# Order of the context and gate-logit matmuls in the third stage's front, and of the modulation steps on the scalar engine

A Trainium2 kernel in raw Bass, reviewed for correctness before it was run.

## The reference

~~~python
import numpy as np
import jax
import jax.numpy as jnp
def _softmax(x, axis=-1):
    return jax.nn.softmax(x, axis=axis)
def _gelu(x):
    return jax.nn.gelu(x, approximate=True)
def _silu(x):
    return jax.nn.silu(x)
def _sigmoid(x):
    return jax.nn.sigmoid(x)
def _layernorm(x, axis=-1, eps=1e-05):
    m = jnp.mean(x, axis=axis, keepdims=True)
    v = jnp.var(x, axis=axis, keepdims=True)
    return (x - m) / jnp.sqrt(v + eps)
def _scatter_add(tgt, idx, src, axis=0):
    return tgt.at[idx].add(src)
def _segment_sum(src, seg, n):
    return jax.ops.segment_sum(src, seg, n)
kernel_name = 'mk_cond_resid_d4_seqx_r2_ed1a04'
def setup_inputs(seed: int=0):
    np.random.seed(seed)
    _w = jnp.asarray
    def _rec_inputs():
        import jax
        import jax.numpy as jnp
        _rk = jax.random.key(seed)
        x = -0.0003929 + 0.9999 * jax.random.normal(jax.random.fold_in(_rk, 1), (2, 2048, 512), jnp.float32)
        _lenS = 2048 - jax.random.randint(jax.random.fold_in(_rk, 7), (2,), 0, max(1, 2048 // 4) + 1, jnp.int32)
        _lenS2 = 2048 - jax.random.randint(jax.random.fold_in(_rk, 8), (2,), 0, max(1, 2048 // 4) + 1, jnp.int32)
        itok_B_0_2 = jax.random.randint(jax.random.fold_in(_rk, 11), (2,), 0, 3, jnp.int32)
        condB_zX = jax.random.uniform(jax.random.fold_in(_rk, 12), (2,), jnp.float32, 0.0, 0.983423)
        condB_zY = jax.random.uniform(jax.random.fold_in(_rk, 13), (2,), jnp.float32, 0.0, 0.979075)
        condB_zR = jax.random.uniform(jax.random.fold_in(_rk, 14), (2,), jnp.float32, 0.0, 0.9968)
        itok_B_0_6 = jax.random.randint(jax.random.fold_in(_rk, 15), (2,), 0, 7, jnp.int32)
        condB_tauraws = -5.74692 + 0.777674 * jax.random.normal(jax.random.fold_in(_rk, 16), (2,), jnp.float32)
        cond_256 = -0.000235209 + 0.019331 * jax.random.normal(jax.random.fold_in(_rk, 17), (2, 128), jnp.float32)
        condB_bn2 = jnp.zeros((2,), jnp.float32)
        cond_1024 = -4.10585e-05 + 0.0199478 * jax.random.normal(jax.random.fold_in(_rk, 19), (2, 512), jnp.float32)
        return (x, itok_B_0_2, condB_zX, condB_zY, condB_zR, itok_B_0_6, condB_tauraws, cond_256, condB_bn2, cond_1024)
    x, itok_B_0_2, condB_zX, condB_zY, condB_zR, itok_B_0_6, condB_tauraws, cond_256, condB_bn2, cond_1024 = _rec_inputs()
    def _L0_cond_setup():
        import jax, jax.numpy as jnp
        import numpy as np
        NEG_INF = -1e+30
        key = jax.random.key(seed)
        k1, k2, k3, k4, k5 = jax.random.split(key, 5)
        B, S, D, A = (16, 512, 512, 128)
        hidden = jax.random.normal(k1, (B, S, D), dtype=jnp.float32)
        W1 = jax.random.normal(k2, (D, A), dtype=jnp.float32) / np.sqrt(D)
        b1 = jax.random.normal(k3, (A,), dtype=jnp.float32) * 0.01
        v = jax.random.normal(k4, (A,), dtype=jnp.float32) / np.sqrt(A)
        prompt_type_ids = jax.random.randint(k5, (B,), 0, 3, dtype=jnp.int32)
        return {'hidden': hidden, 'W1': W1, 'b1': b1, 'v': v, 'prompt_type_ids': prompt_type_ids}
    _L0_cond_all = _L0_cond_setup()
    _L0_cond_in = {k: v for k, v in _L0_cond_all.items() if k in ('W1', 'b1', 'v')}
    del _L0_cond_all
    def _L1_cond_setup():
        import jax, jax.numpy as jnp
        import numpy as np
        key = jax.random.key(seed)
        k1, k2, k3, k4 = jax.random.split(key, 4)
        B, H, W = (64, 512, 512)
        return {'y': jax.random.uniform(k1, (B, H, W), dtype=jnp.float32), 'zX': jax.random.uniform(k2, (B, 1), dtype=jnp.float32), 'zY': jax.random.uniform(k3, (B, 1), dtype=jnp.float32), 'zR': jax.random.uniform(k4, (B, 1), dtype=jnp.float32), 'dx': 1, 'dy': 1}
    _L1_cond_all = _L1_cond_setup()
    _L1_cond_in = {k: v for k, v in _L1_cond_all.items() if k in ()}
    del _L1_cond_all
    def _L2_cond_setup():
        import jax, jax.numpy as jnp
        import numpy as np
        N_PROFILES = 8
        HIDDEN = 512
        BOTTLENECK = 128
        EPS = 1e-05
        key = jax.random.key(seed)
        ks = jax.random.split(key, 8)
        B, S, H, K, P = (16, 1024, HIDDEN, BOTTLENECK, N_PROFILES)
        down_w = jax.random.normal(ks[0], (P, H, K), dtype=jnp.float32) * (1.0 / np.sqrt(H))
        down_b = jax.random.normal(ks[1], (P, K), dtype=jnp.float32) * 0.01
        up_w = jax.random.normal(ks[2], (P, K, H), dtype=jnp.float32) * (1.0 / np.sqrt(K))
        up_b = jax.random.normal(ks[3], (P, H), dtype=jnp.float32) * 0.01
        ln_g = jnp.ones((P, H), dtype=jnp.float32)
        ln_b = jnp.zeros((P, H), dtype=jnp.float32)
        hidden = jax.random.normal(ks[4], (B, S, H), dtype=jnp.float32)
        profile_ids = jax.random.randint(ks[5], (B,), 0, P)
        return {'hidden': hidden, 'profile_ids': profile_ids, 'down_w': down_w, 'down_b': down_b, 'up_w': up_w, 'up_b': up_b, 'ln_g': ln_g, 'ln_b': ln_b}
    _L2_cond_all = _L2_cond_setup()
    _L2_cond_in = {k: v for k, v in _L2_cond_all.items() if k in ('down_w', 'down_b', 'up_w', 'up_b', 'ln_g', 'ln_b')}
    del _L2_cond_all
    def _L3_cond_setup():
        import jax, jax.numpy as jnp
        import numpy as np
        import math
        B, T, E, D = (4, 1024, 512, 4)
        def _tau_init(t):
            a = 0.1 ** (1.0 / max(t - 1, 1))
            tt = -math.log(max(a, 1e-10))
            return math.log(math.exp(tt) - 1 + 1e-10)
        def causal_ema(b, tau_raw):
            alpha = jnp.exp(-jax.nn.softplus(tau_raw)).astype(b.dtype)
            def step(h, bt):
                h = alpha * h + bt
                return (h, h)
            h0 = jnp.zeros((b.shape[0], b.shape[2]), b.dtype)
            _, hs = jax.lax.scan(step, h0, jnp.swapaxes(b, 0, 1))
            return jnp.swapaxes(hs, 0, 1)
        key = jax.random.key(seed)
        ks = jax.random.split(key, 10)
        s = 0.02
        return {'x': jax.random.normal(ks[0], (B, T, E), jnp.float32), 'tau_ctx': jnp.float32(_tau_init(max(T // 2, 4))), 'tau_raws': jnp.array([_tau_init(max(T // 2 ** i, 2)) for i in range(D)], jnp.float32), 'Wg': jax.random.normal(ks[1], (E, 2 * E), jnp.float32) * s, 'bg': jnp.full((E,), -0.5, jnp.float32), 'Wn1': jax.random.normal(ks[2], (E // 4, E), jnp.float32) * s, 'bn1': jnp.zeros((E // 4,), jnp.float32), 'Wn2': jax.random.normal(ks[3], (D, E // 4), jnp.float32) * s, 'bn2': jnp.zeros((D,), jnp.float32), 'blend': jax.random.normal(ks[4], (D, E), jnp.float32) * s, 'Wsoma': jax.random.normal(ks[5], (E, E), jnp.float32) * s, 'bsoma': jnp.zeros((E,), jnp.float32), 'Wtemp': jax.random.normal(ks[6], (E, E), jnp.float32) * s, 'btemp': jnp.zeros((E,), jnp.float32), 'Wout': jax.random.normal(ks[7], (E, E), jnp.float32) * s, 'gamma': jnp.ones((E,), jnp.float32), 'beta': jnp.zeros((E,), jnp.float32)}
    _L3_cond_all = _L3_cond_setup()
    _L3_cond_in = {k: v for k, v in _L3_cond_all.items() if k in ('tau_ctx', 'Wg', 'bg', 'Wn1', 'bn1', 'Wsoma', 'bsoma', 'Wtemp', 'btemp', 'Wout', 'gamma', 'beta')}
    del _L3_cond_all
    return {'x': x, 'itok_B_0_2': itok_B_0_2, 'condB_zX': condB_zX, 'condB_zY': condB_zY, 'condB_zR': condB_zR, 'itok_B_0_6': itok_B_0_6, 'condB_tauraws': condB_tauraws, 'cond_256': cond_256, 'condB_bn2': condB_bn2, 'cond_1024': cond_1024, 'L0_cond_W1': _L0_cond_in['W1'], 'L0_cond_b1': _L0_cond_in['b1'], 'L0_cond_v': _L0_cond_in['v'], 'L2_cond_down_w': _L2_cond_in['down_w'], 'L2_cond_down_b': _L2_cond_in['down_b'], 'L2_cond_up_w': _L2_cond_in['up_w'], 'L2_cond_up_b': _L2_cond_in['up_b'], 'L2_cond_ln_g': _L2_cond_in['ln_g'], 'L2_cond_ln_b': _L2_cond_in['ln_b'], 'L3_cond_tau_ctx': _L3_cond_in['tau_ctx'], 'L3_cond_Wg': _L3_cond_in['Wg'], 'L3_cond_bg': _L3_cond_in['bg'], 'L3_cond_Wn1': _L3_cond_in['Wn1'], 'L3_cond_bn1': _L3_cond_in['bn1'], 'L3_cond_Wsoma': _L3_cond_in['Wsoma'], 'L3_cond_bsoma': _L3_cond_in['bsoma'], 'L3_cond_Wtemp': _L3_cond_in['Wtemp'], 'L3_cond_btemp': _L3_cond_in['btemp'], 'L3_cond_Wout': _L3_cond_in['Wout'], 'L3_cond_gamma': _L3_cond_in['gamma'], 'L3_cond_beta': _L3_cond_in['beta']}
def reference(x, itok_B_0_2, condB_zX, condB_zY, condB_zR, itok_B_0_6, condB_tauraws, cond_256, condB_bn2, cond_1024, L0_cond_W1, L0_cond_b1, L0_cond_v, L2_cond_down_w, L2_cond_down_b, L2_cond_up_w, L2_cond_up_b, L2_cond_ln_g, L2_cond_ln_b, L3_cond_tau_ctx, L3_cond_Wg, L3_cond_bg, L3_cond_Wn1, L3_cond_bn1, L3_cond_Wsoma, L3_cond_bsoma, L3_cond_Wtemp, L3_cond_btemp, L3_cond_Wout, L3_cond_gamma, L3_cond_beta):
    import jax
    import jax.numpy as jnp
    def _L0_cond_ref(hidden, W1, b1, v, prompt_type_ids):
        import jax, jax.numpy as jnp
        import numpy as np
        NEG_INF = -1e+30
        B, S, D = hidden.shape
        attn_in = jnp.tanh(jnp.einsum('bsd,da->bsa', hidden, W1) + b1)
        scores = jnp.einsum('bsa,a->bs', attn_in, v)
        idx = jnp.arange(S)
        j = idx[:, None]
        l = idx[None, :]
        prefix_m = l <= j
        postfix_m = l >= j
        cloze_m = l != j
        pt = prompt_type_ids[:, None, None]
        mask = jnp.where(pt == 0, prefix_m[None], jnp.where(pt == 1, postfix_m[None], cloze_m[None]))
        masked_scores = jnp.where(mask, scores[:, None, :], NEG_INF)
        p = jax.nn.softmax(masked_scores, axis=-1)
        cnt = jnp.sum(mask, axis=-1).astype(hidden.dtype)
        pooled = jnp.einsum('bjl,bld->bjd', p, hidden) / cnt[..., None]
        return pooled
    def _L1_cond_ref(y, zX, zY, zR, dx, dy):
        import jax, jax.numpy as jnp
        import numpy as np
        yp_x = jnp.pad(y, ((0, 0), (0, 0), (1, 1)), mode='reflect')
        lap_x = (yp_x[:, :, :-2] - 2.0 * y + yp_x[:, :, 2:]) / (dx * dx)
        yp_y = jnp.pad(y, ((0, 0), (1, 1), (0, 0)), mode='reflect')
        lap_y = (yp_y[:, :-2, :] - 2.0 * y + yp_y[:, 2:, :]) / (dy * dy)
        du_dt = zX[:, :, None] * lap_x + zY[:, :, None] * lap_y + zR[:, :, None] * y * (1.0 - y)
        return du_dt
    def _L2_cond_ref(hidden, profile_ids, down_w, down_b, up_w, up_b, ln_g, ln_b):
        import jax, jax.numpy as jnp
        import numpy as np
        N_PROFILES = 8
        HIDDEN = 512
        BOTTLENECK = 128
        EPS = 1e-05
        Wd = down_w[profile_ids]
        bd = down_b[profile_ids][:, None]
        Wu = up_w[profile_ids]
        bu = up_b[profile_ids][:, None]
        g = ln_g[profile_ids][:, None]
        b = ln_b[profile_ids][:, None]
        z = jax.nn.relu(jnp.einsum('bsh,bhk->bsk', hidden, Wd) + bd)
        y = hidden + jnp.einsum('bsk,bkh->bsh', z, Wu) + bu
        mu = jnp.mean(y, axis=-1, keepdims=True)
        var = jnp.mean(jnp.square(y - mu), axis=-1, keepdims=True)
        return (y - mu) * jax.lax.rsqrt(var + EPS) * g + b
    def _L3_cond_ref(x, tau_ctx, tau_raws, Wg, bg, Wn1, bn1, Wn2, bn2, blend, Wsoma, bsoma, Wtemp, btemp, Wout, gamma, beta):
        import jax, jax.numpy as jnp
        import numpy as np
        import math
        B, T, E, D = (4, 1024, 512, 4)
        def _tau_init(t):
            a = 0.1 ** (1.0 / max(t - 1, 1))
            tt = -math.log(max(a, 1e-10))
            return math.log(math.exp(tt) - 1 + 1e-10)
        def causal_ema(b, tau_raw):
            alpha = jnp.exp(-jax.nn.softplus(tau_raw)).astype(b.dtype)
            def step(h, bt):
                h = alpha * h + bt
                return (h, h)
            h0 = jnp.zeros((b.shape[0], b.shape[2]), b.dtype)
            _, hs = jax.lax.scan(step, h0, jnp.swapaxes(b, 0, 1))
            return jnp.swapaxes(hs, 0, 1)
        ctx = causal_ema(x, tau_ctx)
        gate_in = jnp.concatenate([x, ctx], axis=-1)
        wg = jax.nn.sigmoid(jnp.einsum('btc,ec->bte', gate_in, Wg) + bg)
        gated = x * wg
        h1 = jax.nn.gelu(jnp.einsum('btc,hc->bth', x, Wn1) + bn1, approximate=False)
        mod = 0.5 + jax.nn.sigmoid(jnp.einsum('bth,dh->btd', h1, Wn2) + bn2)
        traces = jax.vmap(lambda tau, m: causal_ema(gated * m[..., None], tau))(tau_raws, jnp.moveaxis(mod, -1, 0))
        blend_w = jax.nn.softmax(blend, axis=0)
        temporal = jnp.einsum('dbtc,dc->btc', traces, blend_w)
        gate = jax.nn.sigmoid(jnp.einsum('btc,ec->bte', temporal, Wtemp) + btemp)
        soma = jax.nn.gelu(jnp.einsum('btc,ec->bte', x, Wsoma) + bsoma, approximate=False)
        out = jnp.einsum('btc,ec->bte', soma * gate, Wout)
        mu = out.mean(-1, keepdims=True)
        var = out.var(-1, keepdims=True)
        return (out - mu) / jnp.sqrt(var + 1e-05) * gamma + beta
    x = x + _L0_cond_ref(x, L0_cond_W1, L0_cond_b1, L0_cond_v, itok_B_0_2)
    x = x + _L1_cond_ref(x, condB_zX[:, None], condB_zY[:, None], condB_zR[:, None], 1, 1)
    x = x + _L2_cond_ref(x, itok_B_0_6, L2_cond_down_w, L2_cond_down_b, L2_cond_up_w, L2_cond_up_b, L2_cond_ln_g, L2_cond_ln_b)
    x = x + _L3_cond_ref(x, L3_cond_tau_ctx, condB_tauraws, L3_cond_Wg, L3_cond_bg, L3_cond_Wn1, L3_cond_bn1, cond_256, condB_bn2, cond_1024, L3_cond_Wsoma, L3_cond_bsoma, L3_cond_Wtemp, L3_cond_btemp, L3_cond_Wout, L3_cond_gamma, L3_cond_beta)
    return x
_drawn_inputs = setup_inputs
def setup_inputs(seed=0):
    import zlib
    import numpy as np
    out = dict(_drawn_inputs(seed))
    spreads = {'condB_bn2': (0.0, 2.0),
     'L2_cond_ln_g': (1.0, 0.2),
     'L2_cond_ln_b': (0.0, 0.1),
     'L3_cond_bg': (-0.5, 0.6),
     'L3_cond_bn1': (0.0, 2.0),
     'L3_cond_bsoma': (0.0, 0.1),
     'L3_cond_btemp': (0.0, 2.0),
     'L3_cond_gamma': (1.0, 0.2),
     'L3_cond_beta': (0.0, 0.1)}
    factors = {'condB_tauraws': 8.0,
     'cond_256': 4.781,
     'cond_1024': 21.748,
     'L0_cond_W1': 8.0,
     'L0_cond_b1': 200.0,
     'L0_cond_v': 8.0,
     'L2_cond_down_b': 3.479,
     'L3_cond_Wn1': 4.716}
    for name, (base, spread) in spreads.items():
        noise = np.random.default_rng([zlib.crc32(name.encode()), seed]).standard_normal(out[name].shape)
        drawn = base * np.exp(spread * noise) if base else spread * noise
        out[name] = jnp.asarray(drawn.astype(out[name].dtype))
    for name, factor in factors.items():
        out[name] = (out[name] * factor).astype(out[name].dtype)
    return out
~~~

## The kernel before

This version passed the check below.

Parts that the change does not touch are left out, as marked.

~~~python
import math
from contextlib import ExitStack
import concourse.bass as bass
from concourse import mybir
F32 = mybir.dt.float32
F32R = mybir.dt.float32r
I32 = mybir.dt.int32
ALU = mybir.AluOpType
ACT = mybir.ActivationFunctionType
AX = mybir.AxisListType
P = 128
B, T, E = 2, 2048, 512
A = 128
KE = E // P
NT = T // P
GT = 4
GN = GT * P
NG = NT // GT
GROUPS = B * NG
LAST = GROUPS - 1
NEG = -1e30
EPS = 1e-5
Q = 32
N_COEF = 16 * 4
N_PARAMS = 16 * 10
S_MASKS, S_ROWS, S_PARAMS = 34, 2, 13
POOL_N = 31
LAST_X1 = [GT + 1, 2 * GT + 1, 3 * GT + 1, NT]
LAG = 2 * GT
def build_program(nc, x, xT, ptype, zx, zy, zr, profile, tau_raws, wn2, bn2, blend, w1, b1, v,
# ... lines 31 to 33 left out
    with ctx:
        def sb(name, shape, dt=F32, stack=ctx):
            return stack.enter_context(nc.sbuf_tensor(name, shape, dt))
        def sem(name):
            return ctx.enter_context(nc.semaphore(name))
        x2_dram = nc.dram_tensor("x2_scratch", (B * T, E), F32, kind="Internal").ap()
        rows_dram = nc.dram_tensor("rows_scratch", (B, 2, E), F32, kind="Internal").ap()
# ... lines 41 to 56 left out
        wn2_col = sb("wn2_col", [P, 2])
        wg_h = sb("wg_h", [P, 2 * KE, E], F32R)
        wg_l = sb("wg_l", [P, 2 * KE, E], F32R)
        wn1_h = sb("wn1_h", [P, KE, A], F32R)
        wn1_l = sb("wn1_l", [P, KE, A], F32R)
# ... lines 62 to 73 left out
        bank = [ctx.enter_context(nc.psum_tensor(f"bank{i}", [P, 512], F32)) for i in range(8)]
# ... lines 75 to 84 left out
        def load_adapter(sp, b, pid):
            one = bass.ds(pid, 1)
            sp.dma_start(dw[:, b], down_w[one].rearrange("o (k p) a -> p (o k) a", p=P)).then_inc(lw_in[b], 16)
            sp.dma_start(uw[:, b], up_w[one].rearrange("o a e -> (o a) e")).then_inc(lw_in[b], 16)
        NEG_HALF, EPSILON_4, EPSILON, ONE = (consts[:, i:i + 1] for i in range(4))
        col = lambda a: a.rearrange("(k p) -> p k", p=P)
        row = lambda a, n: a.rearrange("(o n) -> o n", o=1).broadcast_to([n, a.shape[0]])
# ... lines 92 to 97 left out
        with s2:
# ... lines 99 to 117 left out
            hb = sb2("hb", [P, 2, GN])
            mod = sb2("mod", [P, 2, GN])
            wide = sb2("wide", [P, KE, GN])
            wgb = sb2("wgb", [P, 2, GN])
# ... lines 122 to 140 left out
        x3T_mm = sem("x3T_mm")
        x3T_hi = sem("x3T_hi")
        x3T_lo = sem("x3T_lo")
        n1_mm = sem("n1_mm")
        n1_act = sem("n1_act")
        mod_mm = sem("mod_mm")
        mod_sig = sem("mod_sig")
        mod_half = sem("mod_half")
        pre_mm = sem("pre_mm")
        ctx_mm = sem("ctx_mm")
        ctx_scan = sem("ctx_scan")
        pre_add = sem("pre_add")
        ctx_kept = sem("ctx_kept")
# ... lines 154 to 181 left out
        rows2_set = sem("rows2_set")
        N1, PRE, CTX, MOD = 1, (5, 0, 2, 5), (6, 1, 3, 6), (7, 4)
        SOMA, DOWN, TEMP, OUT = (2, 3, 4, 7), 0, (3, 4, 7, 0), (3, 4, 7, 0)
        X2T = lambda q: (4, 7, 0, 1) if q else (0, 1, 2, 6)
        UP = lambda q: (1, 5, 6, 2) if q else (1, 2, 6, 0)
        X3T = UP
        ks = range(KE)
        SQRT_E = math.sqrt(E)
        s1 = ExitStack()
        with s1:
# ... lines 192 to 229 left out
            ZX, ZY, NEG_ZR, MID = 0, 1, 3, 4
# ... lines 231 to 245 left out
            HID = ((0, 1, 0, 1), (0, 0, 0, 0))
            SCORE = ((2, 3, 2, 3), (1, 2, 1, 2))
            COLS = 6
            G4, REP = (5, 0), (7, 0)
            TURNED = ((3, 4, 1, 2), (1, 2, 1, 2))
            POOLED, TIME = (3, 4), (5, 7)
# ... lines 252 to 303 left out
            with nc.Block() as block:
# ... lines 305 to 538 left out
                def _(act):
# ... lines 540 to 554 left out
                    def tanh(b, j):
                        n = NG * b + j
                        act.wait_ge(hid_mm, n + 1)
                        if n >= 2:
                            act.wait_ge(score_mm, n - 1)
                        act.activation(hid[:, j % 2], bank[HID[b][j]][:], ACT.Tanh, bias=b1_sb[:])\
                           .then_inc(hid_act, 1)
                    def weights(b, j):
# ... lines 563 to 602 left out
                    def squares(b, j):
                        n = NG * b + j
                        act.wait_ge(x1_done, NT * b + GT * (j + 1))
                        if n == 2:
                            act.wait_ge(x2_done, 1)
                        elif n > 2:
                            act.wait_ge(x2_out[j % 2], 16 * ((n - 2 + j % 2) // 2))
                        act.activation(sqb[:, j % 2], xb[:, b, part(j)], ACT.Square).then_inc(sq_act, 1)
                    def edge_high(b, j):
                        n = NG * b + j
                        act.wait_ge(edge_in[b][j], 16 * (3 if j in (0, NG - 1) else 2))
                        if n >= 2:
                            act.wait_ge(time_mm, GT * (n - 1))
                        act.activation(edge_hl[0:64, j % 2], edge[0:64], ACT.Copy, scale=coef[0:64, ZY, b:b + 1])\
                           .then_inc(edge_hi, 1)
                    def x2_evict(q):
                        if q > 1:
                            act.wait_ge(prod_lo, KE * (q - 1))
                        for k in ks:
                            act.wait_ge(x2T_mm, KE * q + k + 1)
                            act.activation(x2t(q)[:, k], bank[X2T(q)[k]][:], ACT.Copy).then_inc(x2T_ev, 1)
                    def relu(q):
                        act.wait_ge(down_mm, q + 1)
                        act.activation(z[:], bank[DOWN][:], ACT.Relu, bias=db_cols[:, q // NG:q // NG + 1])\
                           .then_inc(z_act, 1)
                    def ln_moments(q, c):
                        n = GT * q + c + 1
                        act.wait_ge(y_add, n)
                        act.activation(nmu_a[:, c:c + 1], sum_a[:, c:c + 1], ACT.Copy, scale=-1.0 / E)\
                           .then_inc(ln_nmu, 1)
                        act.wait_ge(ln_nmu, n)
                        act.activation(junk, y_t[:, c], ACT.Square, bias=nmu_a[:, c:c + 1],
                                       accum_out=ss_a[:, c:c + 1]).then_inc(ln_ss, 1)
                    def x3_evict(q):
                        for k in ks:
                            act.wait_ge(x3T_mm, KE * q + k + 1)
                            if q > 0:
                                act.wait_ge(prod, KE * (q - 1) + k + 1)
                            act.activation(x3f[:, k], bank[X3T(q)[k]][:], ACT.Identity,
                                           bias=shift_cols[:, q // NG, k:k + 1])
                            act.activation(xh[:, k], bank[X3T(q)[k]][:], ACT.Identity,
                                           bias=shift_cols[:, q // NG, k:k + 1]).then_inc(x3T_hi, 1)
                    def n1_gelu(g):
                        act.wait_ge(n1_mm, g + 1)
                        act.activation(nar[:], bank[N1][:], ACT.Gelu, bias=bias_n1[:]).then_inc(n1_act, 1)
                    def mod_sigmoid(g):
                        for d in range(2):
                            act.wait_ge(mod_mm, 2 * g + d + 1)
                            act.activation(mod[:, d], bank[MOD[d]][:], ACT.Tanh, bias=bias_n2[:, d:d + 1], scale=0.5)\
                               .then_inc(mod_sig, 1)
                    def add_half(g):
                        act.wait_ge(mod_sig, 2 * g + 2)
                        act.activation(mod[:], mod[:], ACT.Identity, bias=ONE, scale=0.5).then_inc(mod_half, 1)
                    def keep_ctx(g, k):
                        act.wait_ge(ctx_scan, KE * g + k + 1)
                        act.activation(carry[:, k, 0:1], hb[:, k % 2, GN - 1:GN], ACT.Copy).then_inc(ctx_kept, 1)
                    def sigmoid_gate(g, k):
                        act.wait_ge(pre_add, KE * g + k + 1)
                        act.activation(wgb[:, k % 2], wgb[:, k % 2], ACT.Tanh, bias=bias_g[:, k:k + 1],
                                       scale=0.5)\
                           .then_inc(wg_act, 1)
                    def keep_traces(g, k):
                        act.wait_ge(tr_scan, 2 * (KE * g + k + 1))
                        act.activation(carry[:, k, 1:3], tr[:, k % 2, :, GN - 1], ACT.Copy).then_inc(carried, 1)
                    def trace_hi(g, k):
                        act.wait_ge(blended, KE * g + k + 1)
                        if g > 0:
                            act.wait_ge(temp_mm, KE * g)
                        act.activation(th[:, k], tr[:, k % 2, 1], ACT.Copy).then_inc(t_hi, 1)
                    def soma_gelu(g, k):
                        act.wait_ge(soma_mm, KE * g + k + 1)
                        act.wait_ge(gated, KE * g + k + 1)
                        act.activation(soma[:, k], bank[SOMA[k]][:], ACT.Gelu,
                                       bias=bias_soma[:, k:k + 1]).then_inc(soma_act, 1)
                    def gate(g, k):
                        act.wait_ge(temp_mm, KE * g + k + 1)
                        act.activation(wide[:, k], bank[TEMP[k]][:], ACT.Tanh,
                                       bias=bias_temp[:, k:k + 1], scale=0.5).then_inc(gate_act, 1)
                    def product_hi(g, k):
                        act.wait_ge(prod, KE * g + k + 1)
                        act.activation(ph[:, k], wide[:, k], ACT.Copy).then_inc(prod_hi, 1)
                    def out_moments(g, c):
                        n = GT * g + c + 1
                        act.wait_ge(out_mm, n)
                        act.activation(hb[:, 1], bank[OUT[c]][:], ACT.Identity, accum_out=sum_o[:, c:c + 1])\
                           .then_inc(o_sum, 1)
                        act.wait_ge(o_sum, n)
                        act.activation(nmu_o[:, c:c + 1], sum_o[:, c:c + 1], ACT.Copy, scale=-1.0 / E)\
                           .then_inc(o_nmu, 1)
                        act.wait_ge(o_nmu, n)
                        act.activation(junk, bank[OUT[c]][:], ACT.Square, bias=nmu_o[:, c:c + 1],
                                       accum_out=ss_o[:, c:c + 1]).then_inc(o_ss, 1)
                    def wg_hi(i, hi, stage):
                        act.wait_ge(w_in[i], 16)
                        act.activation(hi, stage, ACT.Copy).then_inc(w_hi, 1)
                    def weight_hi(i, hi, stage):
                        act.wait_ge(w2_in[i], 16)
                        act.activation(hi, stage, ACT.Copy).then_inc(w2_hi, 1)
                    act.wait_ge(pool_const, 7)
                    for j in range(NG):
# ... lines 703 to 727 left out
                    tanh(1, 2)
                    wg_hi(0, wg_h[:, 0:KE], xt0[:])
                    squares(0, 0)
                    weights(1, 1)
                    tanh(1, 3)
                    edge_high(0, 0)
                    weights(1, 2)
                    wg_hi(1, wg_h[:, KE:], xr[:, 0])
                    squares(0, 1)
                    weights(1, 3)
                    block_exps(1)
                    edge_high(0, 1)
                    prob_exps(1)
                    wg_hi(2, wn1_h[:], xt0[:, :, 0:A])
                    sums_raw(1)
                    squares(0, 2)
                    sums_hi(1)
                    bw_evict(1, 0)
                    bw_evict(1, 1)
                    edge_high(0, 2)
                    bw_evict(1, 2)
                    bw_evict(1, 3)
                    probT_evict(1, 0)
                    probT_evict(1, 1)
                    squares(0, 3)
                    probT_evict(1, 2)
                    probT_evict(1, 3)
                    edge_high(0, 3)
                    squares(1, 0)
                    x2_evict(0)
                    edge_high(1, 0)
                    act.wait_ge(cols_in, 16 * 3 * B)
                    relu(0)
                    act.wait_ge(rows2_in, 16 * (1 + B))
                    act.activation(gamma_row[:], gamma_row[:], ACT.Copy, scale=SQRT_E).then_inc(rows2_set, 1)
                    act.activation(ln_g_row[:], ln_g_row[:], ACT.Copy, scale=SQRT_E).then_inc(rows2_set, 1)
                    squares(1, 1)
                    edge_high(1, 1)
                    for c in range(GT):
                        ln_moments(0, c)
                    squares(1, 2)
                    edge_high(1, 2)
                    squares(1, 3)
                    edge_high(1, 3)
                    act.wait_ge(params_set, S_PARAMS)
                    x3_evict(0)
                    act.wait_ge(x2_done, GROUPS)
                    weight_hi(0, ws_h[:], xt0[:])
                    weight_hi(1, wt_h[:], as_slot(prob[:]))
                    for g in range(GROUPS):
                        adapted = g < LAST
                        n1_gelu(g)
                        mod_sigmoid(g)
                        keep_ctx(g, 0)
                        sigmoid_gate(g, 0)
                        add_half(g)
                        keep_traces(g, 0)
                        keep_ctx(g, 1)
                        sigmoid_gate(g, 1)
                        trace_hi(g, 0)
                        keep_traces(g, 1)
                        if g == 0:
                            act.wait_ge(x2_out[0], 16 * (NG - 1))
                            act.wait_ge(x2_out[1], 16 * NG)
                            weight_hi(2, wo_h[:], xt0[:])
                        keep_ctx(g, 2)
                        sigmoid_gate(g, 2)
                        trace_hi(g, 1)
                        if adapted:
                            x2_evict(g + 1)
                        keep_traces(g, 2)
                        keep_ctx(g, 3)
                        sigmoid_gate(g, 3)
                        trace_hi(g, 2)
                        soma_gelu(g, 0)
                        soma_gelu(g, 1)
                        soma_gelu(g, 2)
                        if adapted:
                            relu(g + 1)
                        keep_traces(g, 3)
                        trace_hi(g, 3)
                        soma_gelu(g, 3)
                        if adapted:
                            for c in range(GT):
                                ln_moments(g + 1, c)
                        for k in ks:
                            gate(g, k)
                            if k:
                                product_hi(g, k - 1)
                        product_hi(g, KE - 1)
                        if adapted:
                            x3_evict(g + 1)
                        for c in range(GT):
                            out_moments(g, c)
                @block.tensor
                def _(pe):
                    def hidden(b, j):
                        n = NG * b + j
                        pe.wait_ge(xt_in[b][j], 16)
                        if b == 0 and j >= 2:
                            pe.wait_ge(hid_act, j - 1)
                        elif b == 1:
                            pe.wait_ge(hid_act, n)
                        for k in range(KE):
# ... lines 832 to 834 left out
                    def scores(b, j):
                        n = NG * b + j
                        pe.wait_ge(hid_act, n + 1)
                        if b == 0 and j >= 2:
                            pe.wait_ge(score_use, j - 1)
                        elif b == 1 and j < 2:
                            pe.wait_ge(probT_cp, 3 + j)
                        elif b == 1:
                            pe.wait_ge(score_use, n - 1)
                        pe.matmul(bank[SCORE[b][j]][:], v_rep[:], hid[:, j % 2], start=True, stop=True)
# ... lines 845 to 885 left out
                    def prob_transposes(b, j):
                        pe.wait_ge(prob_act, NG * b + j + 1)
                        if b == 0:
                            pe.wait_ge(bw_cp, j + 1)
                        elif j < 2:
                            pe.wait_ge(bw_cp, NG + j + 3)
                        else:
# ... lines 893 to 897 left out
                    def pooled(b, c):
# ... lines 899 to 904 left out
                        if n == 0:
                            pe.wait_ge(bw_zero, NG)
                        elif n == 1:
                            pe.wait_ge(probT_cp, 2)
                        else:
# ... lines 910 to 913 left out
                    def time_part(b, c):
                        n = NT * b + c
                        if n == 0:
                            pe.wait_ge(masks_set, S_MASKS)
                        elif n >= 2:
                            pe.wait_ge(mixed, n - 1)
                        pe.wait_ge(x1_done, n + 1)
# ... lines 921 to 925 left out
                    def split3(acc, wh, wl, xh_, xl_, start, stop):
                        pe.matmul(acc, wl, xh_, start=start, stop=False)
                        pe.matmul(acc, wh, xl_, start=False, stop=False)
                        return pe.matmul(acc, wh, xh_, start=False, stop=stop)
                    def by_x3(acc, w_h, w_l, off, cols):
                        for i in ks:
                            ins = split3(acc, w_h[:, off + i, cols], w_l[:, off + i, cols], xh[:, i], xl[:, i],
                                         i == 0, i == KE - 1)
                        return ins
                    def chunk(k):
                        return slice(P * k, P * k + P)
                    def x2_transposes(q):
# ... lines 938 to 945 left out
                        for k in ks:
                            if g >= 0 and k == 0:
                                pe.wait_ge(mod_sig, 2 * g + 2)
                            if g >= 0 and k == 2:
                                pe.wait_ge(pre_add, KE * g + 2)
                            if g >= 0 and k == 3:
                                pe.wait_ge(ctx_scan, KE * g + 2)
                            for c in range(GT):
                                last = pe.transpose(bank[X2T(q)[k]][:, chunk(c)], xr[:, q % 2, c, chunk(k)], ident[:])
                            last.then_inc(x2T_mm, 1)
                    def down(q):
                        b = q // NG
                        pe.wait_ge(lw_in[b], 32)
                        pe.wait_ge(x2T_ev, KE * q + 3)
                        for k in ks:
                            if k == KE - 1:
                                pe.wait_ge(x2T_ev, KE * q + KE)
                            last = pe.matmul(bank[DOWN][:], dw[:, b, k], x2t(q)[:, k], start=(k == 0),
                                             stop=(k == KE - 1))
                        last.then_inc(down_mm, 1)
                    def up(q):
                        b, g = q // NG, q - 1
                        pe.wait_ge(z_act, q + 1)
                        for c in range(GT):
                            if g >= 0 and c == 1:
                                pe.wait_ge(pre_add, KE * g + KE)
                            if g >= 0 and c == 2:
                                pe.wait_ge(ctx_scan, KE * g + KE)
                            if g >= 0 and c == 3:
                                pe.wait_ge(soma_act, KE * g + 1)
                            pe.matmul(bank[UP(q)[c]][:], z[:, chunk(c)], uw[:, b], start=True, stop=True)\
                              .then_inc(up_mm, 1)
                    def x3_transposes(q):
                        pe.wait_ge(x3_done, GT * q + GT)
                        for k in ks:
                            for c in range(GT):
                                last = pe.transpose(bank[X3T(q)[k]][:, chunk(c)], xr[:, q % 2, c, chunk(k)], ident[:])
                            last.then_inc(x3T_mm, 1)
                    def front(g):
                        pe.wait_ge(x3T_hi, KE * g + 1)
                        if g == 0:
                            pe.wait_ge(w_lo, 3)
                        for i in ks:
                            pe.wait_ge(x3T_lo, KE * g + i + 1)
                            last = split3(bank[N1][:], wn1_h[:, i], wn1_l[:, i], xh[:, i], xl[:, i],
                                          i == 0, i == KE - 1)
                        last.then_inc(n1_mm, 1)
                        for k in ks:
                            if k == 0:
                                pe.wait_ge(x3T_hi, KE * g + 2)
                                if g == 0:
                                    pe.wait_ge(mixed, NT * B)
                            elif k == 1 and g == 0:
                                pe.wait_ge(x3T_hi, KE)
                            elif k == 1:
                                pe.wait_ge(o_done, GT * g)
                            elif k == 2:
                                pe.wait_ge(x3T_hi, KE * g + KE)
                            else:
                                pe.wait_ge(pre_add, KE * g + 1)
                            by_x3(bank[PRE[k]][:], wg_h, wg_l, 0, chunk(k)).then_inc(pre_mm, 1)
                            if k == 0:
                                pe.wait_ge(x3T_hi, KE * g + 3)
                            elif k == 3:
                                pe.wait_ge(ctx_scan, KE * g + 1)
                            by_x3(bank[CTX[k]][:], wg_h, wg_l, KE, chunk(k)).then_inc(ctx_mm, 1)
                            if k == 0:
                                pe.wait_ge(n1_act, g + 1)
                                if g == 0:
                                    pe.wait_ge(wn2_set, 2)
                                if g > 0:
                                    pe.wait_ge(o_done, GT * (g - 1) + 3)
                                else:
                                    pe.wait_ge(x1_done, NT * B)
                                for d in range(2):
                                    pe.matmul(bank[MOD[d]][:], wn2_rep[:, d], nar[:], start=True, stop=True)\
                                      .then_inc(mod_mm, 1)
                    def soma_in(g, k, adapted):
                        if g == 0 and k == 0:
                            pe.wait_ge(w2_lo, 1)
                        if k == 0:
                            pe.wait_ge(pre_add, KE * g + 3)
                        elif k == 1:
                            pe.wait_ge(ctx_scan, KE * g + 3)
                        elif k == 2 and adapted:
                            pe.wait_ge(x2T_ev, KE * (g + 1) + 1)
                        elif k == 2:
                            pe.wait_ge(mod_sig, 2 * g + 2)
                        elif adapted:
                            pe.wait_ge(x2T_ev, KE * (g + 1) + 2)
                        by_x3(bank[SOMA[k]][:], ws_h, ws_l, 0, chunk(k)).then_inc(soma_mm, 1)
                    def temporal(g):
                        if g == 0:
                            pe.wait_ge(w2_lo, 2)
                        for k in ks:
                            if k < KE - 1:
                                pe.wait_ge(soma_act, KE * g + k + 2)
                            else:
                                pe.wait_ge(pre_add, KE * g + 2)
                            for i in ks:
                                if k == 0:
                                    pe.wait_ge(t_lo, KE * g + i + 1)
                                last = split3(bank[TEMP[k]][:], wt_h[:, i, chunk(k)], wt_l[:, i, chunk(k)],
                                              th[:, i], tl[:, i], i == 0, i == KE - 1)
                            last.then_inc(temp_mm, 1)
                    def output(g):
                        if g == 0:
                            pe.wait_ge(w2_lo, 3)
                        for c in range(GT):
                            for i in ks:
                                if c == 0:
                                    pe.wait_ge(prod_lo, KE * g + i + 1)
                                last = split3(bank[OUT[c]][:], ph[:, i, chunk(c)], pl[:, i, chunk(c)],
                                              wo_h[:, i], wo_l[:, i], i == 0, i == KE - 1)
                            last.then_inc(out_mm, 1)
# ... lines 1061 to 1157 left out
                def _(ve):
# ... lines 1159 to 1306 left out
                        for t in (bias_n2, bias_g, bias_temp):
                            param(ve.tensor_scalar(t[:], t[:], 0.5, None, ALU.mult), False)
                        ve.wait_ge(setup_a, 1)
                        param(ve.tensor_scalar(alpha[:], alpha[:], 1.0, None, ALU.add))
                        param(ve.reciprocal(alpha[:], alpha[:]), False)
                        ve.wait_ge(cols_in, 16 * 3 * B)
                        param(ve.tensor_tensor(shift_cols[:], shift_cols[:], up_cols[:], ALU.subtract))
                    def params_b():
                        ve.wait_ge(setup_a, 2)
                        param(ve.tensor_tensor(blend_t[:, 2], blend_w[:, 0], blend_w[:, 1], ALU.add))
                        param(ve.reciprocal(blend_t[:, 2], blend_t[:, 2]))
                        for d in range(2):
                            param(ve.scalar_tensor_tensor(blend_w[:, d], blend_w[:, d], 0.5, blend_t[:, 2],
                                                              ALU.mult, ALU.mult))
                    def y_sum(q, c):
                        ve.wait_ge(up_mm, GT * q + c + 1)
                        if c == 0:
                            ve.wait_ge(row_add, 16 * (q + 1))
                        ve.scalar_tensor_tensor(y_t[:, c], bank[UP(q)[c]][:], 1.0, xr[:, q % 2, c],
                                                ALU.mult, ALU.add, accum_out=sum_a[:, c:c + 1]).then_inc(y_add, 1)
                    def ln_weigh(q, c):
                        if q == 0 and c == 0:
                            ve.wait_ge(rows2_set, 2)
                        ve.wait_ge(ln_ss, GT * q + c + 1)
                        ve.scalar_tensor_tensor(y_t[:, c], y_t[:, c], nmu_a[:, c:c + 1], ln_g_row[:, q // NG],
                                                ALU.add, ALU.mult).then_inc(ln_w, 1)
                    def ln_apply(q, c):
                        ve.wait_ge(ln_w, GT * q + c + 1)
                        ve.wait_ge(ln_rs, GT * q + c + 1)
                        ve.scalar_tensor_tensor(xr[:, q % 2, c], y_t[:, c], rs_a[:, c:c + 1], xr[:, q % 2, c],
                                                ALU.mult, ALU.add).then_inc(x3_done, 1)
                    def x3_lo(q):
                        for k in ks:
                            ve.wait_ge(x3T_hi, KE * q + k + 1)
                            ve.tensor_tensor(xl[:, k], x3f[:, k], f32(xh[:, k]), ALU.subtract).then_inc(x3T_lo, 1)
                    def logits(g, k):
                        first = g % NG == 0
                        h, w = hb[:, k % 2], wgb[:, k % 2]
                        ve.wait_ge(ctx_mm, KE * g + k + 1)
                        if k >= 2:
                            ve.wait_ge(ctx_kept, KE * g + k - 1)
                        elif not first:
                            ve.wait_ge(ctx_kept, KE * (g - 1) + k + 3)
                        ve.tensor_tensor_scan(h, alpha[:, 0:1].broadcast_to([P, GN]), bank[CTX[k]][:],
                                              0.0 if first else carry[:, k, 0:1], ALU.mult, ALU.add)\
                          .then_inc(ctx_scan, 1)
                        ve.wait_ge(ctx_scan, KE * g + k + 1)
                        ve.tensor_tensor(w, bank[PRE[k]][:], h, ALU.add).then_inc(pre_add, 1)
                    def traces(g, k):
                        first = g % NG == 0
                        t, w = tr[:, k % 2], wgb[:, k % 2]
                        ve.wait_ge(wg_act, KE * g + k + 1)
                        ve.scalar_tensor_tensor(w, w, 1.0, x3f[:, k], ALU.add, ALU.mult).then_inc(gated, 1)
                        if k == 0:
                            ve.wait_ge(mod_half, g + 1)
                        ve.wait_ge(gated, KE * g + k + 1)
                        for d in range(2):
                            ve.scalar_tensor_tensor(t[:, d], w, blend_w[:, d, k:k + 1], mod[:, d],
                                                    ALU.mult, ALU.mult).then_inc(tr_in, 1)
                        if not first:
                            ve.wait_ge(carried, KE * (g - 1) + k + 1)
                        for d in range(2):
                            ve.wait_ge(tr_in, 2 * (KE * g + k) + d + 1)
                            ve.tensor_tensor_scan(t[:, d], alpha[:, 1 + d:2 + d].broadcast_to([P, GN]), t[:, d],
                                                  0.0 if first else carry[:, k, 1 + d:2 + d], ALU.mult, ALU.add)\
                              .then_inc(tr_scan, 1)
                    def blend_traces(g, k):
                        t = tr[:, k % 2]
                        ve.wait_ge(tr_scan, 2 * (KE * g + k + 1))
                        ve.wait_ge(carried, KE * g + k + 1)
                        ve.tensor_tensor(t[:, 1], t[:, 0], t[:, 1], ALU.add).then_inc(blended, 1)
                    def trace_lo(g, k):
                        ve.wait_ge(t_hi, KE * g + k + 1)
                        ve.tensor_tensor(tl[:, k], tr[:, k % 2, 1], f32(th[:, k]), ALU.subtract)\
                          .then_inc(t_lo, 1)
                    def product(g, k):
                        ve.wait_ge(soma_act, KE * g + k + 1)
                        ve.wait_ge(gate_act, KE * g + k + 1)
                        ve.scalar_tensor_tensor(wide[:, k], wide[:, k], 1.0, soma[:, k], ALU.add, ALU.mult).then_inc(prod, 1)
                    def product_lo(g, k):
                        ve.wait_ge(prod_hi, KE * g + k + 1)
                        ve.tensor_tensor(pl[:, k], wide[:, k], f32(ph[:, k]), ALU.subtract).then_inc(prod_lo, 1)
                    def out_apply(g, c):
                        t = wgb[:, c % 2]
                        n = GT * g + c + 1
                        if c == 0:
                            ve.wait_ge(shift_add, 16 * (g + 1))
                        ve.wait_ge(o_ss, n)
                        ve.scalar_tensor_tensor(t, bank[OUT[c]][:], nmu_o[:, c:c + 1], gamma_row[:],
                                                ALU.add, ALU.mult).then_inc(o_w, 1)
                        ve.wait_ge(o_w, n)
                        ve.wait_ge(o_rs, n)
                        ve.scalar_tensor_tensor(xr[:, g % 2, c], t, rs_o[:, c:c + 1], xr[:, g % 2, c],
                                                ALU.mult, ALU.add).then_inc(o_done, 1)
                    def weight_lo(n, hi, lo, stage):
                        ve.wait_ge(w2_hi, n)
                        ve.tensor_tensor(lo, stage, f32(hi), ALU.subtract).then_inc(w2_lo, 1)
                    def tile(b, c):
                        x1(b, c)
                        if b or c >= LAG:
                            mix((NT * b + c - LAG) // NT, (c - LAG) % NT)
                    for j in range(NG):
                        read_scores(0, j)
                    softmax_in(0)
                    normalise_out(0)
# ... lines 1412 to 1421 left out
                    read_scores(1, 1)
                    weight_low(0, wg_h[:, 0:KE], wg_l[:, 0:KE], xt0[:])
                    tile(0, 5)
                    tile(0, 6)
                    read_scores(1, 2)
                    weight_low(1, wg_h[:, KE:], wg_l[:, KE:], xr[:, 0])
                    tile(0, 7)
                    edge_low(0, 0)
# ... lines 1430 to 1543 left out
def kernel(**inputs):
# ... lines 1545 to 1585 left out
    args = {k: nc.dram_tensor(f"in_{k}", a.shape, mybir.dt.from_np(a.dtype), kind="ExternalInput").ap()
            for k, a in arrays.items()}
    args["out"] = nc.dram_tensor("result", (B, T, E), F32, kind="ExternalOutput").ap()
# ... lines 1589 to 1592 left out
~~~

## The change

The change aims to start the context scan earlier in each group. The tensor engine now issues the context product of a chunk before its gate-logit product, and the vector engine waits for the gate-logit product only when it adds it to the scan. On the scalar engine the modulation moves behind the first context carry and gate activation. The modulation's halving is also split per trace, so the first trace input can start as soon as its own half is ready.

~~~diff
--- before.py
+++ after.py
@@ -646,14 +646,15 @@
                         act.wait_ge(n1_mm, g + 1)
                         act.activation(nar[:], bank[N1][:], ACT.Gelu, bias=bias_n1[:]).then_inc(n1_act, 1)
                     def mod_sigmoid(g):
                         for d in range(2):
-                            act.wait_ge(mod_mm, 2 * g + d + 1)
+                            n = 2 * g + d + 1
+                            act.wait_ge(mod_mm, n)
                             act.activation(mod[:, d], bank[MOD[d]][:], ACT.Tanh, bias=bias_n2[:, d:d + 1], scale=0.5)\
                                .then_inc(mod_sig, 1)
-                    def add_half(g):
-                        act.wait_ge(mod_sig, 2 * g + 2)
-                        act.activation(mod[:], mod[:], ACT.Identity, bias=ONE, scale=0.5).then_inc(mod_half, 1)
+                            act.wait_ge(mod_sig, n)
+                            act.activation(mod[:, d], mod[:, d], ACT.Identity, bias=ONE, scale=0.5)\
+                               .then_inc(mod_half, 1)
                     def keep_ctx(g, k):
                         act.wait_ge(ctx_scan, KE * g + k + 1)
                         act.activation(carry[:, k, 0:1], hb[:, k % 2, GN - 1:GN], ACT.Copy).then_inc(ctx_kept, 1)
                     def sigmoid_gate(g, k):
@@ -776,12 +777,11 @@
                     weight_hi(1, wt_h[:], as_slot(prob[:]))
                     for g in range(GROUPS):
                         adapted = g < LAST
                         n1_gelu(g)
-                        mod_sigmoid(g)
                         keep_ctx(g, 0)
                         sigmoid_gate(g, 0)
-                        add_half(g)
+                        mod_sigmoid(g)
                         keep_traces(g, 0)
                         keep_ctx(g, 1)
                         sigmoid_gate(g, 1)
                         trace_hi(g, 0)
@@ -991,8 +991,17 @@
                                           i == 0, i == KE - 1)
                         last.then_inc(n1_mm, 1)
                         for k in ks:
                             if k == 0:
+                                pe.wait_ge(x3T_hi, KE * g + 3)
+                            elif k == 1:
+                                pe.wait_ge(n1_act, g + 1)
+                            elif k == 2:
+                                pe.wait_ge(x3T_hi, KE * g + KE)
+                            elif k == 3:
+                                pe.wait_ge(ctx_scan, KE * g + 1)
+                            by_x3(bank[CTX[k]][:], wg_h, wg_l, KE, chunk(k)).then_inc(ctx_mm, 1)
+                            if k == 0:
                                 pe.wait_ge(x3T_hi, KE * g + 2)
                                 if g == 0:
                                     pe.wait_ge(mixed, NT * B)
                             elif k == 1 and g == 0:
@@ -1003,13 +1012,8 @@
                                 pe.wait_ge(x3T_hi, KE * g + KE)
                             else:
                                 pe.wait_ge(pre_add, KE * g + 1)
                             by_x3(bank[PRE[k]][:], wg_h, wg_l, 0, chunk(k)).then_inc(pre_mm, 1)
-                            if k == 0:
-                                pe.wait_ge(x3T_hi, KE * g + 3)
-                            elif k == 3:
-                                pe.wait_ge(ctx_scan, KE * g + 1)
-                            by_x3(bank[CTX[k]][:], wg_h, wg_l, KE, chunk(k)).then_inc(ctx_mm, 1)
                             if k == 0:
                                 pe.wait_ge(n1_act, g + 1)
                                 if g == 0:
                                     pe.wait_ge(wn2_set, 2)
@@ -1350,18 +1354,19 @@
                         ve.tensor_tensor_scan(h, alpha[:, 0:1].broadcast_to([P, GN]), bank[CTX[k]][:],
                                               0.0 if first else carry[:, k, 0:1], ALU.mult, ALU.add)\
                           .then_inc(ctx_scan, 1)
                         ve.wait_ge(ctx_scan, KE * g + k + 1)
+                        ve.wait_ge(pre_mm, KE * g + k + 1)
                         ve.tensor_tensor(w, bank[PRE[k]][:], h, ALU.add).then_inc(pre_add, 1)
                     def traces(g, k):
                         first = g % NG == 0
                         t, w = tr[:, k % 2], wgb[:, k % 2]
                         ve.wait_ge(wg_act, KE * g + k + 1)
                         ve.scalar_tensor_tensor(w, w, 1.0, x3f[:, k], ALU.add, ALU.mult).then_inc(gated, 1)
-                        if k == 0:
-                            ve.wait_ge(mod_half, g + 1)
                         ve.wait_ge(gated, KE * g + k + 1)
                         for d in range(2):
+                            if k == 0:
+                                ve.wait_ge(mod_half, 2 * g + d + 1)
                             ve.scalar_tensor_tensor(t[:, d], w, blend_w[:, d, k:k + 1], mod[:, d],
                                                     ALU.mult, ALU.mult).then_inc(tr_in, 1)
                         if not first:
                             ve.wait_ge(carried, KE * (g - 1) + k + 1)
~~~

## The check

The check is the build for the chip, then a run in the instruction-level simulator with its race detector on. The run must end, and the outputs must be finite and agree with the reference within bounds. The ways it can end:

A. it passes
B. a data race: two accesses to the same memory (SBUF, PSUM or DRAM) that nothing orders, a PSUM bank conflict among them
C. a semaphore race: a wait that different increments can meet, or an increment or clear that is not ordered with a wait and can change what the wait sees
D. deadlock or hang: instructions wait on each other for ever, whether the build finds the cycle, the simulator stops, or the run times out
E. NaN or inf turns up in an output or on the way
F. wrong values: finite, but they differ from the reference by more than the check allows
G. a read of memory that was never written or still holds another tile's data, or an access out of bounds
H. the build refuses the kernel: no space, an operand or instruction that the hardware rules do not allow, or a check of the builder such as low-precision accumulation
I. the chip stops the program with an error

## The review, before the run

**Bank order in `front`.** The tensor order is now N1(1), CTX0(6), PRE0(5), MOD(7,4), CTX1(1), PRE1(0), CTX2(3), PRE2(2), CTX3(6), PRE3(5).

- CTX0, bank 6: this is `X3T[2]` both for g=0 and for later groups, and `x3T_hi >= KE*g+3` covers its eviction. The N1 loop has also waited `x3T_lo` up to `KE*g+4`, and each of those increments follows its `x3T_hi`. CTX0 no longer follows `mixed >= NT*B` at g=0. Bank 6 is not in POOLED (3,4) or TIME (5,7), and the transposes of X3T(0) already wrote it without that wait.
- CTX1, bank 1: the last reader is `n1_gelu`. The new `n1_act, g + 1` wait covers it, and the MOD wait already did.
- CTX2, bank 3 is `OUT[0]` of the previous group. PRE1 in the preceding trip waited `o_done, GT * g`, so it is free.
- CTX3 waits `ctx_scan, KE*g+1` (bank 6). PRE3 waits `pre_add, KE*g+1` (bank 5).
- The scan of CTX[k] can now overlap the PRE[k] matmul. The pairs are 6/5, 1/0, 3/2 and 6/5, so the banks always differ.

**The add.** `ctx_mm` no longer implies that PRE is done. The new `ve.wait_ge(pre_mm, KE * g + k + 1)` closes this: one increment per k, 32 over eight groups, all from the tensor engine. Later reuse of PRE banks is gated on `pre_add`, which still follows both products.

**Least trusted place: `hb[:, 1]`.** `out_moments(g-1)` writes it as scratch. Formerly `ctx_mm = KE*g+2` came after `o_done >= GT*g`, so the scan of `logits(g, 1)` was ordered behind that scratch. CTX1 now precedes the wait.

The vector engine itself produces `o_done`. The old version would have deadlocked unless `out_apply(g-1, 3)` stood before `logits(g, 1)` in its stream. That `out_apply` waits `o_ss`, which follows the scratch write through `o_sum` and `o_nmu`. The order therefore survives. The write of `wgb[:, 1]` still waits on PRE1, which waits on `o_done`.

For `hb[:, 0]` at g=4, where `first` skips `ctx_kept`, the chain runs from the scalar engine's `keep_ctx(3, 2)` through `x3_evict(4)` and `x3T_hi` to CTX0.

**Modulation counts.** `mod_sig` keeps two increments per group. `mod_half` goes from one to two, 16 in all, and its visible waiter is changed to `2 * g + d + 1`. At g=0 it waits 1 then 2; at g=7 it waits 15 then 16. Trips k=1..3 follow k=0 on the same engine. The in-place Identity waits `mod_sig, n`, so its read of the tanh output is ordered. Only one engine increments each semaphore.

**Reuse of `mod`.** `keep_traces(g, 3)` waits for all eight `tr_scan` counts of the group before the scalar engine reaches the next tanh. The next writes to banks 4 and 7 are the transposes behind `mod_sig, 2*g+2`. In the last group it is `soma_in` k=2, which has the same wait.

**Deadlock.** The scalar engine now needs `ctx_scan` and `pre_add` at `KE*g+1` before modulation. These need only CTX0 and PRE0, which precede MOD in the tensor stream and do not wait on modulation. MOD needs `n1_act`, issued earlier, and `o_done` up to `4*(g-1)+3`, whose scalar inputs finished in the previous trip. `x2_transposes(g+1)` needs `pre_add` from `front(g)`, so it must follow it. No cycle appears.

**Numerics and legality.** The same products accumulate in the same order within each bank. The split Identity computes the same elements. Operand shapes are of forms already in use.

**Residual doubt.** A waiter on `mod_half` in the omitted lines would still use the old count. The visible users of `mod` are only the scalar and vector engines, so this is unlikely.

A 90%, B 4%, C 1%, D 2%, E 0.5%, F 1%, G 0.5%, H 0.5%, I 0.5%

Forecast: A

## The result

The version passed the check. It also gave the right result on a Trainium2 chip.

## Which parts matter

Each of these was run through the same check:

- the change without its part at lines 650 to 655 (from `act.wait_ge(mod_mm, 2 * g + d + 1)`) of the kernel before: deadlocked ("DeadlockException: Deadlock detected! / simulate(): machine quiescent with 31 timeline(s) still parked — deadlock: /   core 0 I-259: parked on SemWait { wait: SyncWait { sync_type: semaphore, id: 158, ant_name: Some("o_done"), wait_mode: sem_ge_imm, wait_value: Some(4), wait_reg: None }, receive_overhead_ns: 0 }")
- the change without its part at lines 995 to 995 (from `pe.wait_ge(x3T_hi, KE * g + 2)`) of the kernel before: deadlocked ("DeadlockException: Deadlock detected! / simulate(): machine quiescent with 41 timeline(s) still parked — deadlock: /   core 0 I-259: parked on SemWait { wait: SyncWait { sync_type: semaphore, id: 158, ant_name: Some("o_done"), wait_mode: sem_ge_imm, wait_value: Some(4), wait_reg: None }, receive_overhead_ns: 0 }")
- the change without its part at lines 1007 to 1011 (from `if k == 0:`) of the kernel before: failed with a data race ("PsumBankConflict: PSUM bank conflict (core 0): DVE READ(bank6) and the earlier PE WRITE(bank6) both use PSUM bank 6, partitions 0-31, and nothing orders them: the earlier instruction is PE instruction #388 and engine DVE is only synchronized with PE instructions through #364. Two engines may not access one 2048-byte PSUM bank within the same 32-partition quadrant at the same time, reads included and whether or not their bytes overlap (here partitions 0-127 on PE and 0-127 on DVE): the bank is one single-ported RAM per partition and the hardware does not ")

## Why

The change moves producers and splits an increment. Each consumer that used to lean on the old order has its own wait or an older chain behind it.

**The add after the scan.** Before, `CTX[k]` came after `PRE[k]` on the tensor engine, so `ctx_mm` implied that both products were done. Now `CTX[k]` comes first. The new `ve.wait_ge(pre_mm, KE * g + k + 1)` orders `ve.tensor_tensor(w, bank[PRE[k]][:], h, ALU.add)` behind its product. `front` raises `pre_mm` once per k, four times a group. Without that wait the vector engine could read the `PRE` bank while the tensor engine still writes it (not run).

**Exactly one context product per chunk.** `ctx_mm` must rise once per k.
- With the early block left out and the late block still deleted, nothing raises `ctx_mm`. The vector engine stops at `ve.wait_ge(ctx_mm, KE * g + k + 1)` in `logits`, and the run deadlocked.
- With the late block kept beside the early one, `CTX[k]` is written twice. The first product already lets the scan start, so the second write is unordered with it. The tool reported `PsumBankConflict` on bank 6, which is `CTX[0]` and `CTX[3]`.
- `by_x3` issues 4 × 3 = 12 matmuls. The vector engine was synchronized through #364 and the conflicting write was #388. The gap of 24 fits one `PRE` product and one repeated `CTX` product. Which group it was is not shown.

**Bank reuse.** `CTX[0]` writes bank 6, the bank of `X3T(q)[2]`, and `x3T_hi >= KE * g + 3` covers that eviction. `CTX[1]` writes bank 1, last read by `n1_gelu`. The new `n1_act` wait covers it, although the `MOD` step at k = 0 already waited for the same value. `CTX[2]` writes bank 3, the previous `OUT[0]`. `PRE[1]` is earlier in the stream and waits `o_done, GT * g`, or `mixed` stands before it at g = 0. `CTX[3]` waits `ctx_scan, KE * g + 1`.

**The scratch in `hb[:, 1]`.** `out_moments(g-1)` writes it, and the scan of `logits(g, 1)` may now be released before the tensor engine waits for `o_done >= GT * g`; the wait at the `MOD` step covers only `GT * (g - 1) + 3`. In the kernel before, that scan needed a matmul held by `o_done >= GT * g`, and `out_apply` on the vector engine raises `o_done`. Since that version ran, `out_apply(g-1, 3)` must precede `logits(g, 1)` in the vector stream. It waits `o_ss`, which follows the scratch write through `o_sum` and `o_nmu`. The vector loop is left out above, so this is an inference.

**Modulation.** The body and the call site have to change together. With lines 650 to 655 left as before, `mod_sigmoid` only does the tanh, `add_half` exists, and its call is still removed. No visible line then raises `mod_half`. The vector engine reaches `ve.wait_ge(mod_half, 2 * g + d + 1)` in `traces(0, 0)` with nobody to release it, and the run deadlocked. The printed `o_done` wait for 4 is downstream, because `out_apply(0, c)` needs the traces first. In the full change there are two increments a group, waited for as `2 * g + d + 1`: 1 and 2 at first, 15 and 16 at the end. The in-place Identity waits `mod_sig, n`.

**No cycle from the later modulation.** Modulation now follows `keep_ctx(g, 0)` and `sigmoid_gate(g, 0)`, which of this group's tensor products need only `CTX[0]` and `PRE[0]`. Both precede `MOD` in the tensor stream, and neither waits for the modulation of the same group.

**Not settled.** No run removes only the `pre_mm` wait, only the `n1_act` wait, or restores the old `mod_half` count.

## On a chip

This version also gave the right result on a Trainium2 chip, so the report answers the question for the run that was made. For the chip's Gelu and Tanh tables, the Trainium skill's "ScalarE: Activation LUTs" says each table is generated to a per-function error budget and is not fp32-exact. Nothing shown says how the simulator evaluates those functions.

## The review in hindsight

The forecast was right. Two steps decided it. One was noticing that "`ctx_mm` no longer implies that PRE is done" and closing it with the new `pre_mm` wait. The other was following `hb[:, 1]` through `o_ss` after the tensor-side wait for `o_done >= GT * g` no longer stood in front of the scan. The `mod_half` counting, two a group and 16 in all, matches the code.

There may be one small gap. In clearing bank 6 for `CTX[0]` at g = 0, the review lists only POOLED and TIME, while `COLS = 6` seems to name that bank too in the earlier stage, though its use is left out above. The second half of the same step covers it, since the transposes of `X3T(0)` had already written bank 6 without the `mixed` wait. The conclusion stands.

## What to carry to other kernels

When two matmul groups swap places, list every consumer that waited only on the later one, and check whether it also needs the group that is now later and has a wait for it. Make sure the moved block was also deleted at its old place: a block missing at both places deadlocked here, and a block present at both gave a PSUM bank conflict. When a helper is folded into another, check that the call site and every wait on its semaphore change with it. The wait that a deadlock report prints first may be far downstream of the increment that is missing.
